# A change to a kernel

A Trainium2 kernel in raw Bass. Each change is traced through the code before it is run; then its result is given, and at the end why.

## The inputs

From the reference program:

~~~python
kernel_name = 'mk_gnn_resnorm_d4_gnn_r8_927f0b'
~~~

The reference program's inputs, by name, type and shape:

~~~text
x: float32 [12500, 64]
src: int32 [200000]
dst: int32 [200000]
edge_attr_64: float32 [200000, 64]
L0_gnn_W: float32 [64, 256]
L0_gnn_att_src: float32 [4, 64]
L0_gnn_att_dst: float32 [4, 64]
L0_gnn_bias: float32 [256]
L0_gnn_Wl: float32 [256, 64]
L0_gnn_bl: float32 [64]
L2_gnn_We_w: float32 [64, 64]
L2_gnn_We_b: float32 [64]
L2_gnn_eps: float32 [1, 1]
L2_gnn_W1: float32 [64, 128]
L2_gnn_b1: float32 [128]
L2_gnn_W2: float32 [128, 64]
L2_gnn_b2: float32 [64]
L3_gnn_Wl1: float32 [128, 64]
L3_gnn_bl1: float32 [128]
L3_gnn_Wr1: float32 [128, 64]
L3_gnn_Wl2: float32 [32, 128]
L3_gnn_bl2: float32 [32]
L3_gnn_Wr2: float32 [32, 128]
L3_gnn_Wl3: float32 [128, 32]
L3_gnn_bl3: float32 [128]
L3_gnn_Wr3: float32 [128, 32]
L3_gnn_Wl4: float32 [64, 128]
L3_gnn_bl4: float32 [64]
L3_gnn_Wr4: float32 [64, 128]
~~~

## The kernel

This version passes the check below. Parts that the changes do not touch are left out, as marked.

~~~python
import math
from contextlib import ExitStack
import concourse.bass as bass
from concourse import mybir
F32 = mybir.dt.float32
BF16 = mybir.dt.bfloat16
F16 = mybir.dt.float16
I16 = mybir.dt.int16
I32 = mybir.dt.int32
ALU = mybir.AluOpType
ACT = mybir.ActivationFunctionType
X_AXIS = mybir.AxisListType.X
P = 128
N_NODES = 12500
N_EDGES = 200000
D = 64
H = 4
HID = 128
LAT = 32
TILES = -(-N_NODES // P)
TAIL = N_NODES - (TILES - 1) * P
NPAD = TILES * P
C = 4
GE = P * C
SLOTS = 8
ROUNDS = -(-N_EDGES // (GE * SLOTS))
GROUPS = ROUNDS * SLOTS
FULL_GROUPS = N_EDGES // GE
EDGE_TAIL_P = (N_EDGES - FULL_GROUPS * GE) // C
TB = 7
BLOCKS = TILES // TB
HALF = TB * P // 2
NEG_SLOPE = 0.2
# ... lines 34 to 40 stand in the diff
STEPS = KT // TB
CHUNK = 8
CHUNKS = KT * P // CHUNK
PER_TILE = P // CHUNK
WIDE_ROW = TILES * CHUNK
# ... lines 46 to 48 left out
AHEAD = 5
# ... lines 50 to 52 left out
UNIT = (TILES + 1) * LAT
# ... lines 54 to 57 left out
        self.eng, self.sem, self.base, self.it, self.per, self.n = eng, sem, 0, 0, 0, 0
# ... lines 59 to 72 left out
def build(nc, x, edge_attr, src_r, dst_r, dst_b, src_c, dst_c, w, out):
    ctx = ExitStack()
    with ctx:
        def sb(name, shape, dt=F32):
            return ctx.enter_context(nc.sbuf_tensor(name, shape, dt))
        def sem(name):
            return ctx.enter_context(nc.semaphore(name))
# ... lines 80 to 86 stand in the diff
            dict(name="sage4", parts=3, n=D, row=3 * D),
        ]
        slots_free = {parts: sem(f"slots_free_{parts}") for parts in (1, 3)}
        gathered = {parts: [sem(f"gathered_{parts}_{s}") for s in range(SLOTS)] for parts in (1, 3)}
        for ps in passes:
            dt = F32 if ps["parts"] == 1 else BF16
            ps["table"] = nc.dram_tensor(f"table_{ps['name']}", (NPAD, ps["row"]), dt, kind="Internal").ap()
            ps["table_tiles"] = ps["table"].rearrange("(t p) w -> p t w", p=P)
            ps["slots_free"], ps["gathered"] = slots_free[ps["parts"]], gathered[ps["parts"]]
            if ps["parts"] == 1:
                for key in ("first_hot", "first_agg", "first_acc", "rest_hot", "rest_agg", "rest_acc"):
                    ps[key] = sem(f"{key}_{ps['name']}")
# ... lines 99 to 106 stand in the diff
        step_sem = {key: sem(key) for key in step_users}
        def block_count(key, name, b):
            return b + (step_users[key].index(name) * BLOCKS + 1)
        tables_before, xp_before, stored = [], [], PAIRS
# ... lines 111 to 117 stand in the diff
        pair_hot, pair_agg, pair_acc = sem("pair_hot"), sem("pair_agg"), sem("pair_acc")
# ... lines 119 to 131 left out
        dstb_free = sem("dstb_free")
        dstb_loaded = [sem(f"dstb_loaded_{s}") for s in range(2)]
        edges_loaded = [sem(f"edges_loaded_{s}") for s in range(SLOTS)]
# ... lines 135 to 140 left out
        chain_sem, late_chain_sem = sem("vector_step"), sem("vector_late_step")
        branch_ready, max_free, max_loaded, max_gathered = sem("branch_ready"), sem("max_free"), sem("max_loaded"), sem("max_gathered")
        max_diag, max_spread = sem("max_diag"), sem("max_spread")
        max_step = [sem(f"max_step_{q}") for q in range(4)]
        out_done = sem("out_done")
# ... lines 146 to 156 stand in the diff
                at, taken[0] = taken[0], taken[0] + cols
# ... lines 158 to 164 stand in the diff
        NODE = sb("NODE", [P, TILES])
# ... lines 166 to 168 left out
        IDENT = sb("IDENT", [P, P])
        ZEROS = sb("ZEROS", [P, GATW], BF16)
        ZERO = ZEROS[:, 0:P]
# ... lines 172 to 192 stand in the diff
        SRC16 = arena((COLS + ROUND_COLS) // 2, dt=I16, at=INDEX_AT)
        taken[0] = 0
        STAGE = arena(TILES * P, dt=BF16)
        MARKS = arena(8 * 512, dt=BF16)
# ... lines 197 to 218 left out
        GAINS = sb("GAINS", [P, STEPS], I32)
        rangev = sb("rangev", [P, 2 * H])
        WIDE = sb("WIDE", [P, 1], I32)
        big = sb("big", [P, TB * H * D])
# ... lines 223 to 230 stand in the diff
            slots = slots if ps["parts"] == 1 else slots.bitcast(BF16)
            ps["buf"] = slots.rearrange("p (s c w) -> p s c w", s=SLOTS, c=C)
            if k + 1 < len(passes) and passes[k + 1]["parts"] == 3:
                ps["rows"] = table_rows[:, 0:TB * passes[k + 1]["row"]].rearrange("p (t w) -> p t w", t=TB)
# ... lines 235 to 242 left out
        onehot_ring = onehots[:, :, :].rearrange("p q v -> p (q v)").bitcast(BF16)
        small = sb("small", [P, 8, TB * H])
        used = [0]
        def early(rows, cols):
            at = used[0]
            used[0] += cols
            return ACC[0:rows, at:at + cols]
        TOP = early(P, TILES * H).rearrange("p (t h) -> p t h", t=TILES)
# ... lines 251 to 256 stand in the diff
        biasb = early(P, 2 * P).rearrange("p (a k) -> p a k", a=2)
        BD = early(P, 2 * P).rearrange("p (a k) -> p a k", a=2)
        bl = early(P, D)
        WeT = early(D, 2 * D).rearrange("p (a k) -> p a k", a=2)
# ... lines 261 to 266 left out
        MST = sb("MST", [P, 2, D])
        CV = sb("CV", [P, D])
        Web = sb("Web", [P, D])
        epsb = sb("epsb", [P, 1])
# ... lines 271 to 290 left out
        ps_gat = ps_exp_all[:, 64:64 + TB * D]
        ps_exp = ps_exp_all[:, 0:C * 2 * H].rearrange("p (c k) -> p c k", c=C)
        def units(lo, cols):
            return ARENA[:, lo * UNIT:lo * UNIT + (TILES + 1) * cols].rearrange("p (t k) -> p t k", k=cols)
# ... lines 295 to 300 stand in the diff
            (att[:, 1, :], w["L0_gnn_att_dst"].rearrange("h d -> (h d)").partition_broadcast(D)),
# ... lines 302 to 323 left out
        def upper_halves(ap):
            dims = ["a", "b", "c", "d"][:len(ap.shape) - 1]
            lead = " ".join(dims[:-1] + [""]) if len(dims) > 1 else ""
            last = dims[-1]
# ... lines 328 to 331 left out
        def wide(eng):
            return eng.value_load(WIDE[0:1, 0:1], min_val=0, max_val=1)
        def settle(eng):
            eng.sem_inc(waits_passed, 1)
# ... lines 336 to 368 left out
        def begin_step(eng, turns, b):
            gain, share, base, _, upto = turns
# ... lines 371 to 373 left out
        def cold_rounds(eng, turns, r0, cold_round):
            gain, share, base, first, upto = turns
# ... lines 376 to 379 left out
            first, upto = eng.snap(first, min_val=0, max_val=ROUNDS), eng.snap(upto, min_val=0, max_val=ROUNDS)
# ... lines 381 to 403 left out
        def _(sp):
            for dst, src in const_loads:
# ... lines 406 to 446 stand in the diff
                sp.dma_start(src_raw, src_c).then_inc(raw_loaded, 16)
# ... lines 448 to 470 left out
            def feed_dense(k):
                ps = passes[k]
                row, before = ps["row"], tables_before[k - 1]
                half = len(PIECES) // 2
                if ps["name"] == "dev":
                    sp.wait_ge(build_over, 1)
                    for q in range(2):
# ... lines 478 to 480 left out
                        sp.dma_start(XP_flat[:, :], ps["nodes"][:, q * SRC_HALF * row:(q + 1) * SRC_HALF * row]).then_inc(xp_loaded, 16)
# ... lines 482 to 487 left out
                per = 2 if passes[k - 1]["name"] in STORING else 1
                def load_nodes(e, c):
# ... lines 490 to 498 stand in the diff
                        load_nodes(b * 2 + 1, b + STEPS)
# ... lines 500 to 509 left out
            with sp.If(wide(sp) > 0):
# ... lines 511 to 517 stand in the diff
                if passes[k]["parts"] == 1:
# ... lines 519 to 522 left out
        def _(pool):
            pool.iota(COL[:, :], [[1, P]], base=0, channel_multiplier=0, allow_small_or_imprecise_dtypes=True).then_inc(consts_ready, 1)
            pool.iota(TBASE[:, :], [[P, TILES]], base=0, channel_multiplier=0, allow_small_or_imprecise_dtypes=True).then_inc(consts_ready, 1)
            pool.iota(NODE[:, :], [[P, TILES]], base=0, channel_multiplier=1, allow_small_or_imprecise_dtypes=True).then_inc(consts_ready, 1)
# ... lines 527 to 532 left out
            pool.iota(big[:, 0:GROUPS], [[1, GROUPS]], base=0, channel_multiplier=0, allow_small_or_imprecise_dtypes=True).then_inc(group_numbers, 1)
# ... lines 534 to 539 left out
            with pool.If(wide(pool) > 0):
                with pool.Fori(0, GROUPS) as g:
# ... lines 542 to 548 stand in the diff
                    pool.indirect_dma_start(ps["buf"][:, s, c, 0:ps["row"]], None, ps["table"][:, :],
                                            bass.IndirectOffsetOnAxis(idx[:, s, c:c + 1], 0)).then_inc(ps["gathered"][s], 16)
            def gather_all(k):
                ps, order = passes[k], full_order[k]
                pool.wait_ge(table_done, 16 * tables_before[k])
                with pool.Fori(0, ROUNDS) as i:
                    for s in range(SLOTS):
                        pool.wait_ge(ps["slots_free"], i * SLOTS + (order * GROUPS + s + 1))
                        pool.wait_ge(idx_loaded[s], i * 16 + (order * ROUNDS * 16 + 16))
                        settle(pool)
                        gather(ps, s)
            def gather_cold(k):
                ps = passes[k]
                pool.wait_ge(table_done, 16 * tables_before[k])
                with pool.Fori(0, pool.value_load(INFO[0:1, 1:2], min_val=1, max_val=ROUNDS)) as i:
                    for s in range(SLOTS):
                        pool.reg_add(taken_slots, taken_slots, 1)
                        pool.wait_ge(ps["slots_free"], pool.snap(taken_slots, min_val=1, max_val=8 * GROUPS))
# ... lines 567 to 627 left out
        def _(pe):
# ... lines 629 to 644 left out
            for k in range(2):
                last = pe.matmul(ps_agg[:, 0:D], biasb[:, k, :], Wl[:, k, :], start=(k == 0), stop=(k == 1))
            last.then_inc(prep_t, 1)
# ... lines 648 to 650 left out
            with pe.Fori(0, PAIRS) as b:
                pe.wait_ge(score_in, b + 1)
                settle(pe)
                for q in range(2):
                    for j in range(TB):
                        last = pe.transpose(ps_turn[0:D, q * 1024 + j * P:q * 1024 + (j + 1) * P],
                                            big[:, (q * TB + j) * D:(q * TB + j + 1) * D], IDENT[:, :])
                    last.then_inc(score_t, 1)
                for q in range(2):
                    pe.wait_ge(score_c, b * 2 + (q + 1))
                    for j in range(q * TB, (q + 1) * TB):
                        last = pe.matmul(ps_out[:, j * 2 * H:(j + 1) * 2 * H], bigT[0:D, j * P:(j + 1) * P], Wa[:, :], start=True, stop=True)
                last.then_inc(score_mm, 1)
# ... lines 664 to 666 left out
            def pass_tensor(k):
                ps = passes[k]
                gat = ps["name"] == "gat"
                n, parts, buf = ps["n"], ps["parts"], ps["buf"]
                hots = [onehot[0], onehot[1], onehot_rest] if parts == 1 else [onehot_h[0], onehot_h[1], onehot_rest_h]
                def aggregate(hot, s, done):
                    sums = ps_sums[hot]
                    if gat:
# ... lines 675 to 681 stand in the diff
                        for q in range(parts):
                            if gat:
                                lhs, rhs = hots[hot][:, c, :], msg[:, s % 2, c, :]
                            elif parts == 1:
# ... lines 686 to 692 stand in the diff
                    count = pe.snap(rest, min_val=1, max_val=GROUPS * TILES)
# ... lines 694 to 705 left out
                def expand(g, lo, hi):
# ... lines 707 to 709 left out
                    with pe.Fori(lo, hi) as t:
# ... lines 711 to 713 left out
                        for c in range(C):
                            for q in range(3):
                                last = pe.matmul(ps_exp[:, c, :], nodehot[:, c * P:(c + 1) * P],
                                                 VALS[:, bass.ds(t, 1), q, :].rearrange("p a k -> p (a k)"),
                                                 start=False, stop=False)
                        last.then_inc(expand_done, 1)
                    pe.matmul(ps_exp_all[:, 0:C * 2 * H], ZERO[:, :], ZERO[:, 0:C * 2 * H],
                              start=False, stop=True).then_inc(expand_open, 1)
                def one_round(i):
                    for s in range(SLOTS):
                        g = i * SLOTS + s
                        load_spans(pe, spans, s, g)
                        last = (s - 1) % SLOTS, *last_span(pe, spans, s)
# ... lines 727 to 729 left out
                        further_tiles(*last)
                        if gat:
                            fill(6)
# ... lines 733 to 744 stand in the diff
                            pe.wait_ge(ps["first_acc"], g + 1)
# ... lines 746 to 749 left out
                pe.wait_ge(pass_open, full_order[k] + 1)
# ... lines 751 to 756 left out
                def dense(b, late=None):
# ... lines 758 to 760 left out
                    if gat:
                        pe.wait_ge(step_sem["copied"], block_count("copied", "gat", b))
# ... lines 763 to 768 left out
            def build_tensor():
# ... lines 770 to 774 left out
                def count(c, marks, opens, closes):
                    for q in range(2):
                        at = (c % 2) * 1024 + q * 512
                        last = pe.matmul(ps_turn[:, at:at + WIDE_ROW // 2], marks[:, 0:P], marks[:, P + q * (WIDE_ROW // 2):P + (q + 1) * (WIDE_ROW // 2)],
# ... lines 779 to 805 left out
            def dense_unit(k, t, u, srcs):
                ps = passes[k]
                n = 3 * ps["n"]
                XP = XP_flat[:, 0:srcs * n].rearrange("p (b w) -> p b w", b=srcs)
# ... lines 810 to 874 left out
            with pe.If(wide(pe) > 0):
                with pe.Fori(0, GROUPS) as g:
                    pe.wait_ge(max_diag, g + 1)
                    for h in range(H):
                        last = pe.matmul(ps_turn[:, h * GE:(h + 1) * GE], max_ones, max_diags[:, h, :, :].rearrange("p c v -> p (c v)"),
                                         start=True, stop=True)
                    last.then_inc(max_spread, 1)
# ... lines 882 to 892 left out
        def _(act):
            act.dma_start(dst_i, dst_r).then_inc(dst_loaded, 16)
            act.dma_start(X[:, :, :], x.rearrange("(t p) d -> p t d", p=P)).then_inc(x_loaded, 16)
# ... lines 896 to 900 left out
            act.activation(WSELF[:, :, :], WSELF[:, :, :], ACT.Exp).then_inc(self_exp, 1)
            def one_round(i):
                for s in range(SLOTS):
# ... lines 904 to 909 stand in the diff
                    for c in range(C):
# ... lines 911 to 913 left out
                    act.activation(onehots[:, s % 2, :], distance, ACT.Relu, scale=-1.0, bias=ONE[:, :]).then_inc(passes[0]["first_hot"], 1)
            def node_scalar(k, b, blk):
# ... lines 916 to 932 left out
                act.wait_ge(rows_ready[k + 1], b + 1)
                if name == "sage4":
# ... lines 935 to 940 stand in the diff
                    source, cols = ps["rows"], nxt["row"] // 3
                    act.wait_ge(table_done, b * 32 + tables_before[k] * 16)
                    settle(act)
                    for q in range(3):
                        act.activation(source[:, :, q * cols:(q + 1) * cols],
                                       upper_halves(parts_of(TB * cols)[q]).rearrange("p (t k) -> p t k", t=TB), ACT.Copy).then_inc(rows_cut, 1)
                    act.wait_ge(rows_cut, b * 3 + (STORING.index(name) * BLOCKS * 3 + 3))
                    act.sem_inc(rows_free, 1)
                    act.dma_start(nxt["nodes"][:, bass.ds(blk * (TB * nxt["row"]), TB * nxt["row"])], source.rearrange("p t w -> p (t w)")).then_inc(table_done, 16)
                act.dma_start(nxt["table_tiles"][:, bass.ds(blk * TB, TB), :], source).then_inc(table_done, 16)
            def build_scalar():
                stage = act.alloc_register("act_stage")
                act.reg_mov(stage, 0)
                with act.Fori(0, KT) as t:
# ... lines 955 to 957 left out
                    for c in range(PER_TILE):
                        act.wait_ge(chunk_done, t * PER_TILE + (c + 3))
                        settle(act)
                        sums = ps_turn[:, (c % 2) * 1024:(c % 2) * 1024 + 1024].rearrange("p (q k) -> p q k", q=2)[:, :, 0:WIDE_ROW // 2]
                        act.activation(to[:, :, c * CHUNK:(c + 1) * CHUNK].rearrange("p (q b) v -> p q b v", q=2),
                                       sums.rearrange("p q (b v) -> p q b v", v=CHUNK), ACT.Copy).then_inc(chunk_read, 1)
                    act.reg_alu(stage, stage, TILES * P, ALU.bitwise_xor)
# ... lines 965 to 970 stand in the diff
                    sweep(act, one_round, lambda: None, gat_copy, lambda b: node_scalar(0, b, b))
                    build_scalar()
                elif passes[k]["parts"] == 1:
# ... lines 974 to 984 left out
            act.wait_ge(out_done, 16 * BLOCKS)
        def same(dst, src):
            return nc.vector.tensor_scalar(dst, src, 1.0, None, ALU.mult)
        def node_vector(ve, step, k, split, b, blk):
            ps = passes[k]
            name, acc = ps["name"], acc_of[k]
            def blocked(ap):
                return ap[:, bass.ds(blk * TB, TB), :]
            def view(buf, cols):
                return buf.rearrange("p (t k) -> p t k", t=TB) if cols is None else buf[:, 0:TB * cols].rearrange("p (t k) -> p t k", t=TB)
            def bcast(ap, cols):
                return ap.unsqueeze(2).broadcast_to([P, TB, cols])
            def row(ap, cols=D):
# ... lines 998 to 1012 left out
            def store_parts(cols):
                v = parts_of(TB * cols)
                for q in range(2):
                    step(ve.tensor_tensor(v[q + 1], v[q], upper_halves(v[q]), ALU.subtract))
                ve.sem_inc(rows_ready[k + 1], 1)
            if name in STORING:
                if name != "gat":
                    ve.wait_ge(rows_free, b + (STORING.index(name) * BLOCKS + 2))
            y = view(tmp[:, 0, :], D)
# ... lines 1022 to 1029 stand in the diff
                both = view(big, 2 * D)
                if not isinstance(b, int):
                    ve.wait_ge(step_sem["turned"], block_count("turned", "gat", b) + 1)
# ... lines 1033 to 1036 left out
            if name == "dev":
# ... lines 1038 to 1049 left out
                ve.sem_inc(dev_in, 1)
                ve.wait_ge(dev_out, b + 1)
# ... lines 1052 to 1065 stand in the diff
                step(ve.tensor_tensor(y, y, row(b2[:, :]), ALU.add))
                layer_norm(b, y, xb)
                step(same(view(big, D), xb))
                store_parts(D)
            if name == "sage1":
                stack = view(big, 2 * D)
# ... lines 1072 to 1087 left out
            if name == "sage3":
                stack = view(big, 2 * LAT)
# ... lines 1090 to 1097 left out
            if name == "sage4":
# ... lines 1099 to 1102 left out
                ve.sem_inc(rows_ready[k + 1], 1)
        def gat_normalise(ve, step, b):
# ... lines 1105 to 1109 left out
            step(ve.reciprocal(small[:, 5, 0:TB], small[:, 5, 0:TB]))
            step(same(rdeg, small[:, 5, 0:TB]))
# ... lines 1112 to 1118 stand in the diff
        @block.vector
        def _(ve):
# ... lines 1121 to 1124 left out
            rest, spread = ve.alloc_register("ve_rest"), ve.alloc_register("ve_spread")
# ... lines 1126 to 1132 stand in the diff
            dst3 = DST[:, C:].rearrange("p (g c) -> p g c", c=C)
            step(ve.tensor_reduce(extreme[:, 0, :], dst3, X_AXIS, ALU.min))
# ... lines 1135 to 1202 left out
            with ve.Fori(0, PAIRS) as b:
# ... lines 1204 to 1210 left out
                table = score_rows.rearrange("p (t k) -> p t k", t=2 * TB)
# ... lines 1212 to 1226 left out
            step(ve.tensor_scalar(rangev[:, 1:2], rangev[:, 0:1], SCORE_RANGE, None, ALU.is_gt))
# ... lines 1228 to 1234 stand in the diff
                ve.wait_ge(max_step[3], 2)
                ve.sem_inc(max_free, 1)
                with ve.Fori(0, GROUPS) as g:
# ... lines 1238 to 1241 left out
                    ve.tensor_tensor(max_diags, IDENT[:, :].unsqueeze(1).unsqueeze(1).broadcast_to([P, H, C, P]),
                                     slot.unsqueeze(3).broadcast_to([P, H, C, P]), ALU.mult).then_inc(max_diag, 1)
                    ve.wait_ge(max_spread, g + 1)
                    settle(ve)
# ... lines 1246 to 1252 stand in the diff
                        ve.wait_ge(max_step[1], done)
                        ve.tensor_reduce(max_new, max_vals, X_AXIS, ALU.max).then_inc(max_step[2], 1)
                        ve.wait_ge(max_step[2], done)
                        ve.tensor_tensor(TOP[:, bass.ds(t, 1), :], TOP[:, bass.ds(t, 1), :], max_new.unsqueeze(1), ALU.max).then_inc(max_step[3], 1)
                        ve.wait_ge(max_step[3], done + 2)
# ... lines 1258 to 1276 left out
            split(v8, VALS, lambda d, q: d[:, :, q, :])
            ve.wait_ge(self_exp, 1)
            ve.sem_inc(slots_free[1], SLOTS - 1)
# ... lines 1280 to 1286 stand in the diff
                gat = name == "gat"
                acc = acc_of[k]
                oh = [*onehot, onehot_rest] if ps["parts"] == 1 else [*onehot_h, onehot_rest_h]
# ... lines 1290 to 1315 left out
                        ve.sem_inc(ps["slots_free"], 1)
                def spread_dst(i, s, lo, hi):
                    ve.wait_ge(dstb_loaded[s % 2], i * (SLOTS // 2 * 16) + (16 * (s // 2) + 16))
                    settle(ve)
                    with ve.Fori(lo, hi) as t:
                        ve.wait_ge(expand_done, ve.snap(spread, min_val=1, max_val=GROUPS * TILES + 1))
                        ve.tensor_scalar(nodehot[:, :], dstb[:, s % 2, :], NODE[:, bass.ds(t, 1)], None, ALU.is_equal).then_inc(nodehot_ready, 1)
                        ve.reg_add(spread, spread, 1)
                def one_round(i):
                    for s in range(SLOTS):
# ... lines 1326 to 1337 left out
                        ve.tensor_tensor(lg[:, 0, :, :], ps_exp[:, :, 0:H], buf[:, s, :, D:D + H], ALU.add).then_inc(score_sum, 1)
                        ve.tensor_scalar(dst_in[:, s % 2, :], DST[:, bass.ds(g * C + C, C)], TBASE[:, bass.ds(lo, 1)], None, ALU.subtract).then_inc(hot_in, 1)
                        ve.wait_ge(score_sum, g + 1)
                        ve.scalar_tensor_tensor(lg[:, 1, :, :], lg[:, 0, :, :], NEG_SLOPE, lg[:, 0, :, :], ALU.mult, ALU.max).then_inc(score_leaky, 1)
                        ve.wait_ge(score_leaky, g + 1)
                        ve.tensor_tensor(lg[:, 2, :, :], lg[:, 1, :, :], ps_exp[:, :, H:2 * H], ALU.add).then_inc(logit_ready, 1)
                        rest_begin(g, *last_span(ve, spans, s))
# ... lines 1345 to 1351 stand in the diff
                        settle(ve)
# ... lines 1353 to 1362 left out
                if gat:
# ... lines 1364 to 1371 stand in the diff
                    ve.reg_mov(reg, value)
                if gat:
                    ve.reg_mov(spread, 1)
                    ve.wait_ge(score_rows_free, PAIRS + 1)
# ... lines 1376 to 1383 stand in the diff
                if gat:
# ... lines 1385 to 1394 left out
                def late(b):
                    late_step.start(b, LATE_STEPS)
                    node_vector(ve, late_step, k, split, b, b)
                    assert late_step.n == late_step.per
# ... lines 1399 to 1404 stand in the diff
                ve.sem_inc(chunk_read, 2)
# ... lines 1406 to 1425 left out
                number, within, upto, downto, meets = spare
# ... lines 1427 to 1514 left out
            def pass_dense(k):
                ps = passes[k]
# ... lines 1517 to 1522 stand in the diff
                    ve.tensor_copy(idx[:, s, :], SRC16[:, bass.ds(g * C, C)]).then_inc(ps["slots_free"], 1)
                def hot(cols, t):
                    ring = onehot_ring[:, bass.ds(ve.snap(turn, min_val=0, max_val=1024), GE)].rearrange("p (c v) -> p c v", c=C)
# ... lines 1526 to 1617 left out
def kernel(**inputs):
# ... lines 1619 to 1622 left out
    pad = GROUPS * GE - N_EDGES
    src = np.pad(np.asarray(inputs["src"]), (0, pad), constant_values=0).reshape(GROUPS, P, C)
# ... lines 1625 to 1631 stand in the diff
        "dst_c": np.ascontiguousarray(dst[:GROUPS].reshape(GROUPS * C, P).T),
        "dst_b": np.ascontiguousarray(dst.transpose(0, 2, 1)).reshape(GROUPS + 1, GE),
# ... lines 1634 to 1642 left out
~~~

## The check

Each version is built for the chip and then run in the instruction-level simulator with its race detector on. The run must end, and the outputs must be finite and agree with the reference within bounds. A version can fail by a data race, a semaphore race, a deadlock, NaN or inf, wrong values, a read of memory that it has not written, or a refusal by the build. The simulator fills memory that was never written with NaN and refuses most reads of bytes that still belong to an earlier tile.

## Change 1, to the kernel above

~~~diff
--- before.py
+++ after.py
@@ -34,7 +34,8 @@
 SCORE_RANGE = 16.0
 FAR = -3e38
 LN_EPS = 1e-5
-GATW = H * D + H + 1
+MSGW = H * D + D
+GATW = MSGW + H + 1
 GAT_ROW = D + H
 PAIRS = BLOCKS // 2
 KT = 49
@@ -80,7 +81,7 @@
         passes = [
             dict(name="gat", parts=1, n=GATW, row=GAT_ROW),
             dict(name="dev", parts=3, n=2 * D, row=6 * D),
-            dict(name="gine", parts=1, n=2 * D, row=D),
+            dict(name="gine", parts=3, n=D, row=3 * D),
             dict(name="sage1", parts=3, n=D, row=3 * D),
             dict(name="sage2", parts=3, n=LAT, row=3 * LAT),
             dict(name="sage3", parts=3, n=LAT, row=3 * LAT),
@@ -99,8 +100,9 @@
             else:
                 ps["nodes"] = nc.dram_tensor(f"nodes_{ps['name']}", (P, TILES * ps["row"]), BF16, kind="Internal").ap()
         counts = nc.dram_tensor("counts", (KT, P, TILES * P), BF16, kind="Internal").ap()
+        edge_sums = nc.dram_tensor("edge_sums", (P, TILES * D), F32, kind="Internal").ap()
         ranges = nc.dram_tensor("ranges", (P, TB * 2), I32, kind="Internal").ap()
-        STORING = ["gat", "gine", "sage1", "sage2", "sage3"]
+        STORING = ["gat", "dev", "gine", "sage1", "sage2", "sage3"]
         mlp, norm = ["gine", "sage1", "sage3"], ["gat", "dev", "gine", "sage4"]
         step_users = {"stack_ready": ["gat"] + mlp, "turned": ["gat"] + mlp, "copied": ["gat"] + mlp, "hidden": mlp,
                       "relued": mlp, "product": ["gat"] + mlp, "var_ready": norm, "std_ready": norm}
@@ -111,7 +113,7 @@
         for k, ps in enumerate(passes):
             tables_before.append(stored)
             stored += BLOCKS * (2 if ps["name"] in STORING else 1)
-        xp_loads = [0, 2, 0, BLOCKS, BLOCKS, BLOCKS, BLOCKS]
+        xp_loads = [0, 2, BLOCKS, BLOCKS, BLOCKS, BLOCKS, BLOCKS]
         full_order = {k: i for i, k in enumerate(k for k, ps in enumerate(passes) if ps["parts"] == 1)}
         xp_before = [sum(xp_loads[:k]) for k in range(len(passes))]
         table_done = sem("table_done")
@@ -146,11 +148,13 @@
         waits_passed = sem("waits_passed")
         score_mm, score_in, score_rows_free, group_numbers = sem("score_mm"), sem("score_in"), sem("score_rows_free"), sem("group_numbers")
         product_read = sem("product_read")
+        old_x_loaded, edge_sums_stored, edge_sums_loaded = sem("old_x_loaded"), sem("edge_sums_stored"), sem("edge_sums_loaded")
         dev_in, dev_out = sem("dev_in"), sem("dev_out")
         pass_open = sem("pass_open")
         rows_ready = [None] + [sem(f"rows_ready_{k}") for k in range(1, len(passes) + 1)]
-        X = sb("X", [P, TILES, D])
-        ARENA = sb("ARENA", [P, 33602])
+        WHOLE = sb("ARENA", [P, TILES * D + 33602])
+        X = WHOLE[:, 0:TILES * D].rearrange("p (t d) -> p t d", d=D)
+        ARENA = WHOLE[:, TILES * D:TILES * D + 33602]
         taken = [0]
         def arena(cols, shape=None, dt=F32, at=None):
             if at is None:
@@ -158,7 +162,15 @@
             assert at + cols <= 33602
             ap = ARENA[:, at:at + cols]
             return ap if dt is F32 else ap.bitcast(dt)
-        ACC = arena(TILES * GATW)
+        ACC_AT = TILES * D + 33602 - TILES * GATW
+        ACC = WHOLE[:, ACC_AT:ACC_AT + TILES * GATW]
+        gat_taken = [0]
+        def gat_area(cols, dt=F32, at=None):
+            if at is None:
+                at, gat_taken[0] = gat_taken[0], gat_taken[0] + cols
+            assert at + cols <= ACC_AT
+            ap = WHOLE[:, at:at + cols]
+            return ap if dt is F32 else ap.bitcast(dt)
         DEG = sb("DEG", [P, TILES])
         RDEG = sb("RDEG", [P, TILES])
         DST = sb("DST", [P, (GROUPS + 1) * C])
@@ -172,21 +184,24 @@
         SPAN = sb("SPAN", [P, GROUPS + 1, 2], I32)
         SCHED = sb("SCHED", [P, BLOCKS + 2], I32)
         idx = sb("idx", [P, SLOTS, C], I32)
-        dstb = arena(2 * GE, dt=I32).rearrange("p (a e) -> p a e", a=2)
-        gat_slots = arena(SLOTS * C * GAT_ROW)
+        dstb = gat_area(2 * GE, dt=I32).rearrange("p (a e) -> p a e", a=2)
+        gat_slots = gat_area(SLOTS * C * GAT_ROW)
         table_rows = sb("table_rows", [P, TB * 6 * D], BF16)
         onehots = sb("onehots", [P, 2, C * P])
         onehot = [onehots[:, q, :].rearrange("p (c v) -> p c v", c=C) for q in range(2)]
         onehot_h = [onehots[:, q, :].bitcast(BF16)[:, 0:C * P].rearrange("p (c v) -> p c v", c=C) for q in range(2)]
         ONE = sb("ONE", [P, 1])
         dst_in = sb("dst_in", [P, 2, C])
-        nodehot = arena(GE // 2, dt=BF16)
-        msg = arena(2 * C * H * D).rearrange("p (a c k) -> p a c k", a=2, c=C)
-        wparts = arena(2 * C * 3 * (H + 1)).rearrange("p (a c q h) -> p a c q h", a=2, c=C, q=3)
-        lg = arena(3 * C * H).rearrange("p (a c h) -> p a c h", a=3, c=C)
-        VALS = arena(TILES * 3 * H, dt=BF16).rearrange("p (t q k) -> p t q k", t=TILES, q=3)
-        ASRC = arena(TILES * 2 * H).rearrange("p (t k) -> p t k", t=TILES)
-        WSELF = arena(TILES * H).rearrange("p (t h) -> p t h", t=TILES)
+        nodehot = gat_area(GE // 2, dt=BF16)
+        msg = gat_area(2 * C * MSGW).rearrange("p (a c k) -> p a c k", a=2, c=C)
+        wparts = gat_area(2 * C * 3 * (H + 1)).rearrange("p (a c q h) -> p a c q h", a=2, c=C, q=3)
+        lg = gat_area(3 * C * H).rearrange("p (a c h) -> p a c h", a=3, c=C)
+        old_x = gat_area(TB * D).rearrange("p (t d) -> p t d", t=TB)
+        VALS_AT = ACC_AT - TILES * 3 * H
+        assert gat_taken[0] <= VALS_AT and TILES * D + TILES * H <= VALS_AT
+        VALS = gat_area(TILES * 3 * H, dt=BF16, at=VALS_AT).rearrange("p (t q k) -> p t q k", t=TILES, q=3)
+        WSELF = gat_area(TILES * H, at=TILES * D).rearrange("p (t h) -> p t h", t=TILES)
+        ASRC = onehots[:, :, :].rearrange("p q v -> p (q v)")[:, 0:TILES * 2 * H].rearrange("p (t k) -> p t k", t=TILES)
         XP_AT, RING_AT, SLOTS_AT, INDEX_AT = 4 * UNIT, 4 * UNIT + 9408, 4 * UNIT + 9408 + 6272, 4 * UNIT + 9408 + 6272 + 4096
         XP_flat = arena(9408, dt=BF16, at=XP_AT)
         RING = arena(6272, dt=BF16, at=RING_AT).rearrange("p (b v) -> p b v", b=TILES)
@@ -223,8 +238,7 @@
         dst_i = big[:, 0:GROUPS * C].bitcast(I32)
         bigT = sb("bigT", [P, TB * H * D])
         for k, ps in enumerate(passes):
-            wide = {"gine": 2 * D}.get(ps["name"], ps["row"])
-            n_buf = SLOTS * C * wide // (1 if ps["parts"] == 1 else 2)
+            n_buf = SLOTS * C * ps["row"] // (1 if ps["parts"] == 1 else 2)
             at = RING_AT + 3136 if ps["name"] == "dev" else SLOTS_AT
             slots = gat_slots if k == 0 else arena(n_buf, at=at)
             assert k == 0 or at + n_buf <= INDEX_AT
@@ -251,6 +265,8 @@
         max_diags = early(P, H * GE).rearrange("p (h c v) -> p h c v", h=H, c=C)
         max_vals = early(P, H * GE).rearrange("p (h e) -> p h e", h=H)
         max_mask, max_ones, max_new = early(P, GE), early(P, P), early(P, H)
+        max_dstb = early(P, GE).bitcast(I32)
+        max_rows = early(P, C * GAT_ROW).rearrange("p (c w) -> p c w", c=C)
         W = early(D, H * D)
         att = early(D, 2 * H * D).rearrange("p (a k) -> p a k", a=2)
         biasc = early(P, 2)
@@ -295,6 +311,7 @@
         acc_of = [ACC[:, :].rearrange("p (t k) -> p t k", k=GATW)] + [
             units({"dev": 0, "gine": 0, "sage1": 0, "sage2": 3, "sage3": 1, "sage4": 0}[ps["name"]], ps["n"]) for ps in passes[1:]]
         Q2, Z, Q4 = units(2, LAT), units(0, LAT), units(2, D)
+        ESUM = ARENA[:, 2 * UNIT:2 * UNIT + TILES * D].rearrange("p (t d) -> p t d", d=D)
         const_loads = [
             (W[:, :], w["L0_gnn_W"]),
             (att[:, 0, :], w["L0_gnn_att_src"].rearrange("h d -> (h d)").partition_broadcast(D)),
@@ -406,41 +423,23 @@
                 sp.dma_start(dst, src).then_inc(loaded, 16)
             def feed(k):
                 ps = passes[k]
-                order = full_order[k]
                 def load_dst(s, g):
                     sp.wait_ge(dstb_free, g + 1)
                     sp.dma_start(dstb[:, s % 2, :], dst_b[bass.ds(g, 1), :].rearrange("a e -> (a e)").partition_broadcast(P)).then_inc(dstb_loaded[s % 2], 16)
                 def load_idx(s, g):
-                    sp.wait_ge(ps["slots_free"], g + (order * GROUPS + 1))
+                    sp.wait_ge(ps["slots_free"], g + 1)
                     sp.dma_start(idx[:, s % SLOTS, :], src_r[:, bass.ds(g * C, C)]).then_inc(idx_loaded[s % SLOTS], 16)
-                def one(i, s, edges):
-                    g = i * SLOTS + s
-                    load_idx(s, g)
-                    if ps["name"] == "gine":
-                        if not edges:
-                            sp.sem_inc(edges_loaded[s], 16)
-                        else:
-                            sp.dma_start(ps["buf"][0:edges, s, :, D:2 * D],
-                                         edge_attr[bass.ds(g * GE, edges * C), :].rearrange("(p c) d -> p c d", c=C)).then_inc(edges_loaded[s], 16)
-                if ps["name"] == "gat":
-                    load_dst(0, 0)
-                    for s in range(AHEAD):
-                        load_idx(s, s)
-                    with sp.Fori(0, ROUNDS - 1) as i:
-                        for s in range(SLOTS):
-                            load_idx(s + AHEAD, i * SLOTS + (s + AHEAD))
-                            load_dst(s + 1, i * SLOTS + (s + 1))
+                load_dst(0, 0)
+                for s in range(AHEAD):
+                    load_idx(s, s)
+                with sp.Fori(0, ROUNDS - 1) as i:
                     for s in range(SLOTS):
-                        if s + AHEAD < SLOTS:
-                            load_idx(s + AHEAD, (ROUNDS - 1) * SLOTS + s + AHEAD)
-                        load_dst(s + 1, (ROUNDS - 1) * SLOTS + s + 1)
-                else:
-                    with sp.Fori(0, ROUNDS - 1) as i:
-                        for s in range(SLOTS):
-                            one(i, s, P)
-                    for s in range(SLOTS):
-                        g = (ROUNDS - 1) * SLOTS + s
-                        one(ROUNDS - 1, s, P if g < FULL_GROUPS else EDGE_TAIL_P if g == FULL_GROUPS else 0)
+                        load_idx(s + AHEAD, i * SLOTS + (s + AHEAD))
+                        load_dst(s + 1, i * SLOTS + (s + 1))
+                for s in range(SLOTS):
+                    if s + AHEAD < SLOTS:
+                        load_idx(s + AHEAD, (ROUNDS - 1) * SLOTS + s + AHEAD)
+                    load_dst(s + 1, (ROUNDS - 1) * SLOTS + s + 1)
             def build_sync(sp):
                 sp.wait_ge(arena_open, 1)
                 sp.dma_start(dst_raw, dst_c).then_inc(raw_loaded, 16)
@@ -490,9 +489,13 @@
                     sp.wait_ge(table_done, e * (16 * per) + 16 * (before + per))
                     settle(sp)
                     sp.dma_start(XP_flat[:, bass.ds(c * (TB * row), TB * row)], ps["nodes"][:, bass.ds(c * (TB * row), TB * row)]).then_inc(xp_loaded, 16)
-                if passes[k - 1]["parts"] == 1:
-                    with sp.Fori(0, BLOCKS) as b:
-                        load_nodes(b, b)
+                if passes[k - 1]["name"] == "dev":
+                    with sp.Fori(0, STEPS) as b:
+                        load_nodes(b, b + STEPS)
+                    with sp.Fori(0, STEPS) as b:
+                        load_nodes(b + STEPS, b)
+                    sp.wait_ge(rows_ready[k], BLOCKS)
+                    sp.dma_start(ESUM.rearrange("p t d -> p (t d)"), edge_sums).then_inc(edge_sums_loaded, 16)
                 else:
                     with sp.Fori(0, STEPS) as b:
                         load_nodes(b * 2, b)
@@ -511,7 +514,7 @@
                 with sp.Fori(0, GROUPS) as g:
                     sp.wait_ge(max_free, g + 1)
                     sp.dma_start(idx[:, 0, :], src_r[:, bass.ds(g * C, C)]).then_inc(max_loaded, 16)
-                    sp.dma_start(dstb[:, 0, :], dst_b[bass.ds(g, 1), :].rearrange("a e -> (a e)").partition_broadcast(P)).then_inc(max_loaded, 16)
+                    sp.dma_start(max_dstb, dst_b[bass.ds(g, 1), :].rearrange("a e -> (a e)").partition_broadcast(P)).then_inc(max_loaded, 16)
             feed(0)
             build_sync(sp)
             for k in range(1, len(passes)):
@@ -542,7 +545,7 @@
                     pool.wait_ge(max_loaded, g * 32 + 32)
                     settle(pool)
                     for c in range(C):
-                        pool.indirect_dma_start(passes[0]["buf"][:, 0, c, :], None, passes[0]["table"][:, :],
+                        pool.indirect_dma_start(max_rows[:, c, :], None, passes[0]["table"][:, :],
                                                 bass.IndirectOffsetOnAxis(idx[:, 0, c:c + 1], 0)).then_inc(max_gathered, 16)
             def gather(ps, s):
                 for c in range(C):
@@ -675,7 +678,7 @@
                         upper = upper_halves([*(onehots[:, q, :] for q in range(2)), onehot_rest_flat][hot])
                         for c in range(C):
                             for q in range(3):
-                                pe.matmul(sums[:, H * D:H * D + (H if q else H + 1)], upper[:, c * P:(c + 1) * P],
+                                pe.matmul(sums[:, MSGW:MSGW + (H if q else H + 1)], upper[:, c * P:(c + 1) * P],
                                           upper_halves(wparts[:, s % 2, c, q, 0:H if q else H + 1]),
                                           start=(c == 0 and q == 0), stop=(c == C - 1 and q == 2))
                     for c in range(C):
@@ -686,7 +689,7 @@
                                 lhs, rhs = hots[hot][:, c, :], buf[:, s, c, 0:n]
                             else:
                                 lhs, rhs = hots[hot][:, c, :], buf[:, s, c, q * n:(q + 1) * n]
-                            last = pe.matmul(sums[:, 0:H * D if gat else n], lhs, rhs, start=(c == 0 and q == 0), stop=(c == C - 1 and q == parts - 1))
+                            last = pe.matmul(sums[:, 0:MSGW if gat else n], lhs, rhs, start=(c == 0 and q == 0), stop=(c == C - 1 and q == parts - 1))
                     last.then_inc(done, 1)
                 def further_tile(prev):
                     pe.reg_add(rest, rest, 1)
@@ -733,12 +736,10 @@
                             pe.wait_ge(messages_ready, g * 2 + 2)
                             settle(pe)
                             pe.wait_ge(ps["first_hot"], g + 2)
+                            pe.wait_ge(edges_loaded[s], i * 16 + 16)
                         else:
                             pe.wait_ge(ps["gathered"][s], i * (16 * C) + (full_order[k] * ROUNDS + 1) * 16 * C)
                         settle(pe)
-                        if ps["name"] == "gine":
-                            pe.wait_ge(edges_loaded[s], i * 16 + 16)
-                            settle(pe)
                         if not gat:
                             pe.wait_ge(ps["first_hot"], g + 1)
                             settle(pe)
@@ -904,6 +905,7 @@
                     act.wait_ge(logit_ready, i * SLOTS + (s + 2))
                     act.activation(wparts[:, s % 2, :, 0, 0:H], lg[:, 2, :, :], ACT.Exp).then_inc(weight_ready, 1)
                     g = i * SLOTS + s
+                    act.dma_start(msg[:, s % 2, :, H * D:MSGW], edge_attr[bass.ds(g * GE, GE), :].rearrange("(p c) d -> p c d", c=C)).then_inc(edges_loaded[s], 16)
                     act.wait_ge(passes[0]["first_hot"], g + 1)
                     settle(act)
                     act.wait_ge(hot_in, g + 1)
@@ -935,6 +937,9 @@
                     act.dma_start(out[bass.ds(blk * (TB * P), TB * P), :].rearrange("(t p) d -> p t d", p=P),
                                   X[:, bass.ds(blk * TB, TB), :]).then_inc(out_done, 16)
                     return
+                if name == "gat":
+                    act.dma_start(edge_sums[:, bass.ds(blk * (TB * D), TB * D)].rearrange("p (t d) -> p t d", t=TB),
+                                  acc_of[0][:, bass.ds(blk * TB, TB), H * D:MSGW]).then_inc(edge_sums_stored, 16)
                 nxt = passes[k + 1]
                 source = X[:, bass.ds(blk * TB, TB), :]
                 if name in STORING:
@@ -965,6 +970,9 @@
             def gat_copy(b, late):
                 late()
                 act.wait_ge(step_sem["turned"], block_count("turned", "gat", b))
+                act.wait_ge(product_read, b + 1)
+                settle(act)
+                act.dma_start(old_x, x.rearrange("(t p) d -> p t d", p=P)[:, bass.ds(b * TB, TB), :]).then_inc(old_x_loaded, 16)
                 act.activation(bigT[:, :], ps_turn[:, 0:TB * H * D], ACT.Copy).then_inc(step_sem["copied"], 1)
             for k in range(len(passes)):
                 if k == 0:
@@ -1022,8 +1030,10 @@
             a = blocked(acc)
             xb = blocked(X)
             if name == "gat":
+                xb = a[:, :, 0:D]
                 ve.wait_ge(step_sem["product"], block_count("product", ps["name"], b))
-                step(ve.tensor_tensor(y, view(ps_gat, D), xb, ALU.add))
+                ve.wait_ge(old_x_loaded, b * 16 + 16)
+                step(ve.tensor_tensor(y, view(ps_gat, D), old_x, ALU.add))
                 ve.sem_inc(product_read, 1)
                 step(ve.tensor_tensor(y, y, row(CV[:, :]), ALU.add))
                 layer_norm(b, y, xb)
@@ -1052,14 +1062,15 @@
                 step(ve.tensor_tensor(v, v, y, ALU.mult))
                 step(ve.tensor_tensor(y, v, xb, ALU.add))
                 layer_norm(b, y, xb)
-                ve.sem_inc(rows_ready[k + 1], 1)
+                step(same(view(big, D), xb))
+                store_parts(D)
             if name == "gine":
                 stack = view(big, 2 * D)
                 u = view(tmp[:, 2, :], D)
                 step(ve.tensor_tensor(u, row(Web[:, :]), bcast(DEG[:, bass.ds(blk * TB, TB)], D), ALU.mult))
                 step(ve.tensor_tensor(u, u, a[:, :, 0:D], ALU.add))
                 step(ve.scalar_tensor_tensor(stack[:, :, 0:D], xb, epsb[:, :], u, ALU.mult, ALU.add))
-                step(same(stack[:, :, D:2 * D], a[:, :, D:2 * D]))
+                step(same(stack[:, :, D:2 * D], blocked(ESUM)))
                 ve.sem_inc(step_sem["stack_ready"], 1)
                 ve.wait_ge(step_sem["product"], block_count("product", ps["name"], b))
                 step(ve.tensor_tensor(y, view(ps_out, D), xb, ALU.add))
@@ -1112,7 +1123,7 @@
             sums = a[:, :, 0:H * D].rearrange("p t (h d) -> p t h d", h=H)
             b4 = big[:, :].rearrange("p (t h d) -> p t h d", t=TB, h=H)
             dd = small[:, 6, 0:TB * H].rearrange("p (t h) -> p t h", t=TB)
-            step(ve.tensor_scalar(dd, a[:, :, H * D:H * D + H], 1e-16, None, ALU.add))
+            step(ve.tensor_scalar(dd, a[:, :, MSGW:MSGW + H], 1e-16, None, ALU.add))
             step(ve.reciprocal(dd, dd))
             step(ve.tensor_tensor(b4, sums, dd.unsqueeze(3).broadcast_to([P, TB, H, D]), ALU.mult))
             ve.sem_inc(step_sem["stack_ready"], 1)
@@ -1126,7 +1137,6 @@
             step(ve.memset(ZEROS[:, :], 0.0))
             step(ve.memset(ONE[:, :], 1.0))
             step(ve.memset(BD[:, :, :], 0.0))
-            step(ve.memset(wparts[:, :, :, :, H:H + 1], 1.0))
             step(ve.memset(DST[:, 0:C], -1.0))
             ve.wait_ge(dst_loaded, 16)
             step(ve.tensor_copy(DST[:, C:], dst_i))
@@ -1228,7 +1238,7 @@
             step(ve.tensor_copy(WIDE[:, :], rangev[:, 1:2]))
             ve.sem_inc(branch_ready, 1)
             with ve.If(wide(ve) > 0):
-                slot = passes[0]["buf"][:, 0, :, D:D + H].rearrange("p c h -> p h c")
+                slot = max_rows[:, :, D:D + H].rearrange("p c h -> p h c")
                 ve.reg_mov(rest, 0)
                 ve.memset(max_ones, 1.0).then_inc(max_step[3], 1)
                 same(TOP, a_src).then_inc(max_step[3], 1)
@@ -1246,7 +1256,7 @@
                     with ve.Fori(lo, hi) as t:
                         ve.reg_add(rest, rest, 1)
                         done = ve.snap(rest, min_val=1, max_val=GROUPS * TILES)
-                        ve.tensor_scalar(max_mask, dstb[:, 0, :], NODE[:, bass.ds(t, 1)], FAR, ALU.not_equal, ALU.mult).then_inc(max_step[0], 1)
+                        ve.tensor_scalar(max_mask, max_dstb, NODE[:, bass.ds(t, 1)], FAR, ALU.not_equal, ALU.mult).then_inc(max_step[0], 1)
                         ve.wait_ge(max_step[0], done)
                         ve.tensor_tensor(max_vals, ps_turn[:, :].rearrange("p (h e) -> p h e", h=H),
                                          max_mask.unsqueeze(1).broadcast_to([P, H, GE]), ALU.add).then_inc(max_step[1], 1)
@@ -1280,7 +1290,7 @@
             ve.sem_inc(rows_free, 2)
             ve.sem_inc(product_read, 1)
             ve.sem_inc(dstb_free, 2)
-            node_steps = {"gat": 7, "dev": 19, "gine": 17, "sage1": 6, "sage2": 5, "sage3": 6, "sage4": 11}
+            node_steps = {"gat": 7, "dev": 22, "gine": 17, "sage1": 6, "sage2": 5, "sage3": 6, "sage4": 11}
             def pass_vector(k):
                 ps = passes[k]
                 name, n, buf = ps["name"], ps["n"], ps["buf"]
@@ -1345,7 +1355,7 @@
                         spread_dst(i, s + 1, *next_span(ve, spans, s))
                         ve.wait_ge(weight_ready, g + 1)
                         ve.tensor_tensor(weights[1], weights[0], upper_halves(weights[0]), ALU.subtract).then_inc(weight_rest, 1)
-                        ve.tensor_tensor(msg[:, s % 2, :, :].rearrange("p c (h d) -> p c h d", h=H),
+                        ve.tensor_tensor(msg[:, s % 2, :, 0:H * D].rearrange("p c (h d) -> p c h d", h=H),
                                          buf[:, s, :, 0:D].unsqueeze(2).broadcast_to([P, C, H, D]),
                                          weights[0].unsqueeze(3).broadcast_to([P, C, H, D]), ALU.mult).then_inc(messages_ready, 1)
                         ve.wait_ge(ps["first_acc"], g + 1)
@@ -1364,8 +1374,10 @@
                     step(ve.tensor_tensor(acc[:, :, 0:H * D].rearrange("p t (h d) -> p t h d", h=H),
                                           X[:, :, :].unsqueeze(2).broadcast_to([P, TILES, H, D]),
                                           WSELF[:, :, :].unsqueeze(3).broadcast_to([P, TILES, H, D]), ALU.mult))
-                    step(ve.tensor_copy(acc[:, :, H * D:H * D + H], WSELF[:, :, :]))
+                    step(ve.tensor_copy(acc[:, :, MSGW:MSGW + H], WSELF[:, :, :]))
+                    step(ve.memset(acc[:, :, H * D:MSGW], 0.0))
                     step(ve.memset(acc[:, :, GATW - 1:GATW], 0.0))
+                    step(ve.memset(wparts[:, :, :, :, H:H + 1], 1.0))
                 else:
                     step(ve.memset(acc, 0.0))
                 for reg, value in ((rest, 0), (spans[3][0], 0), (spans[3][1], 1)):
@@ -1376,8 +1388,6 @@
                     settle(ve)
                     ve.sem_inc(logit_ready, 1)
                     ve.sem_inc(ps["first_hot"], 1)
-                if name == "gine":
-                    step(ve.tensor_scalar(epsb[:, :], epsb[:, :], 1.0, None, ALU.add))
                 ve.sem_inc(ps["first_acc"], 1)
                 ve.sem_inc(ps["rest_acc"], 1)
                 ve.sem_inc(pass_open, 1)
@@ -1399,6 +1409,8 @@
                 sweep(ve, one_round, finish, dense, late if gat else None)
                 step.close(BLOCKS)
             def build_vector():
+                step(ve.tensor_copy(X, acc_of[0][:, :, 0:D]))
+                ve.wait_ge(edge_sums_stored, 16 * BLOCKS)
                 ve.sem_inc(arena_open, 1)
                 ve.sem_inc(chunk_done, 2)
                 ve.sem_inc(more_free, 2)
@@ -1517,6 +1529,9 @@
                 name, n, acc = ps["name"], ps["n"], acc_of[k]
                 per = node_steps[name]
                 step(ve.memset(acc, 0.0))
+                if name == "gine":
+                    step(ve.tensor_scalar(epsb[:, :], epsb[:, :], 1.0, None, ALU.add))
+                    ve.wait_ge(edge_sums_loaded, 16)
                 r0 = ve.value_load(INFO[0:1, 0:1], min_val=0, max_val=ROUNDS - 1)
                 begin_turns(ve, turns)
                 def take_indices(s, g):
@@ -1625,7 +1640,7 @@
     dst = np.pad(np.asarray(inputs["dst"]), (0, pad + GE), constant_values=NPAD - 1).reshape(GROUPS + 1, P, C)
     arrays = {
         "x": np.pad(np.asarray(inputs["x"]), ((0, NPAD - N_NODES), (0, 0))),
-        "edge_attr": np.asarray(inputs["edge_attr_64"]),
+        "edge_attr": np.pad(np.asarray(inputs["edge_attr_64"]), ((0, pad), (0, 0))),
         "src_r": np.ascontiguousarray(src.transpose(1, 0, 2)).reshape(P, GROUPS * C),
         "dst_r": np.ascontiguousarray(dst[:GROUPS].transpose(1, 0, 2)).reshape(P, GROUPS * C),
         "src_c": np.ascontiguousarray(src.reshape(GROUPS * C, P).T),
~~~

### Trace

1. Hunks in order.
- Constants: `MSGW`=320, `GATW`=325.
- `passes`: gine becomes parts=3, n=64, row=192.
- New DRAM `edge_sums`; "dev" joins `STORING`; `xp_loads[2]`=14.
- New semaphores `old_x_loaded`, `edge_sums_stored`, `edge_sums_loaded`.
- `X` and `ARENA` become slices of one tensor `WHOLE`; `ACC` moves to its end; `gat_area` hands out columns from 0.
- `dstb`, `gat_slots`, `nodehot`, `msg`, `wparts`, `lg`, `VALS`, `WSELF` move to `gat_area`, where `old_x` is added; `ASRC` moves into `onehots`.
- Slot width uses `ps["row"]`; `max_dstb`, `max_rows` and `ESUM` are added.
- SP: `feed` serves gat only; `feed_dense` gets a dev branch plus the `ESUM` load; the wide branch loads `max_dstb`. Pool gathers into `max_rows`.
- PE: weight columns at `MSGW`, message width 320, `edges_loaded` wait moved to gat.
- ACT: edge DMA into `msg`, `edge_sums` store, `old_x` load.
- DVE: gat normalises into `acc`, dev stores parts, gine reads `ESUM`; memsets move; dev step count is 22; `X` is rebuilt in `build_vector`.
- Host: `edge_attr` is padded.

2. Layout in fp32 columns of `WHOLE`. TILES=98, so `X` is 0..6272 and WHOLE has 6272+33602=39874. ACC takes 98*325=31850, so `ACC_AT`=8024. Then `dstb` 0..1024, `gat_slots` 1024..3200 (8*4*68=2176), `nodehot` ..3456, `msg` ..6016 (2*4*320=2560), `wparts` ..6136, `lg` ..6184, `old_x` ..6632. `VALS` is 6848..8024 and `WSELF` 6272..6664. Both asserts hold: 6632 and 6664 are at most 6848. Total SBUF changes only by ZEROS, 64 bf16 columns or 128 bytes. Consequence: `dstb`, `gat_slots`, `nodehot`, `msg`, `wparts` and `lg` all lie inside `X`, and `old_x` overlaps the end of `X` and most of `WSELF`.

3. Is `X` dead before these buffers are written? Its last read in the gat phase is in `pass_vector`: `step(ve.tensor_tensor(acc[:, :, 0:H * D]..., X[:, :, :].unsqueeze(2)..., WSELF...` , about 25088 elements per lane on DVE. The `wparts` memset of ones was moved from the top of the DVE program to after this read, so that write is ordered behind it.

4. `dstb`: who writes it first, and after what? SP runs `feed(0)`, whose first act is `load_dst(0, 0)`: `sp.wait_ge(dstb_free, g + 1)`, that is >=1, then a DMA into `dstb[:, 0, :]`, WHOLE columns 0..512, which is `X` tiles 0..7. The count comes from `ve.sem_inc(dstb_free, 2)`, printed in the DVE body before `def pass_vector(k)`, hence executed before any call of it. At that point the read of step 3 has not been issued. Nothing in `load_dst` mentions `pass_open` or a DVE step.

5. Could an unseen wait hold SP back? `feed(0)` follows `with sp.If(wide(sp) > 0):` directly in the printed lines. A wait placed before that If cannot be on `pass_vector`: in the wide case DVE needs SP's loads in this branch (pool waits `max_loaded`, DVE reads `max_rows`) before it reaches `pass_vector`, so such a wait would hang that branch. In the narrow case the branch is skipped. Therefore SP may issue the load as soon as `dstb_free` is 2.

6. The same question for `gat_slots`. `load_idx(0, 0)` waits `slots_free` >= 1, and `ve.sem_inc(slots_free[1], SLOTS - 1)` raises it to 7, again before `pass_vector`. `gather_all(0)` waits `table_done` 16*PAIRS, `slots_free` 1..7 and `idx_loaded`, then writes slots 0..6 at columns 1024 and up: 272 columns per slot, `X` tiles 16 and up. The printed body has no wait on the acc initialisation. Pool's call site is left out, but step 4 stands without it.

7. Is there any ordering by queue or time? The load is a DMA from SP and the read is on DVE; the two are separate instruction streams, and the Trainium skill's overview says engines synchronise only through semaphores. A DMA has about 2 µs of fixed cost, while 25088 fp32 elements at 0.96 GHz take some 26 µs, so overlap is likely as well as unordered. In the kernel before, `X` was its own tensor and the early release of `dstb_free` and `slots_free` was harmless; the release lines were not moved. This is an unordered write against a read of the same SBUF bytes.

8. Other writers into X. `nodehot`, `lg` and the DVE part of `msg` are written in rounds by DVE after its own initialisation steps. The ACT edge DMA into `msg` follows `act.wait_ge(logit_ready, i * SLOTS + (s + 2))`; the extra logit increment stands after the acc init, and a count of 2 needs the first group's logits. That closes against `X`. In the other direction, PE now waits `edges_loaded[s]` >= i*16+16, one semaphore per slot, before using it.

9. `old_x`: ACT waits `product_read` >= b+1, preset to 1 by DVE and incremented after each read of `old_x`, so block b waits for block b-1. For b=0, WSELF is already consumed. DVE waits `old_x_loaded` b*16+16. Ordered.

10. Wide path: `max_dstb` and `max_rows` are in the ACC area, dead before the acc init. `ASRC` needs 98*8=784 of the 1024 columns of `onehots`. Fine.

11. PSUM: 325 fp32 is 1300 bytes, under the 2048-byte bank. The weight group finishes before the message matmul with `start` clears bits, and no later weight matmul needs them. Fine.

12. Later passes: `ESUM` is 6336..12608 of ARENA, below `XP_AT`=12672; gine's acc ends at 6336. Its load waits `rows_ready[k]` >= 14, after dev's blocks. Dev adds `same` plus two subtracts: 19+3=22. The copy `X` from ACC has disjoint ranges (0..6272 against 8024 up), and `arena_open` follows `edge_sums_stored` 16*14. The host pads `edge_attr`, so its last slice is in bounds.

13. Weighing: the only fault found is the early release. Steps 4 and 5 show the SP load into `dstb` unordered with DVE's read of `X`, on every schedule as far as ordering goes; wrong values would be only its symptom. The forecast is that the race detector reports a data race on `WHOLE` as the gat pass opens.

Verdict before the run: it fails with a data race (chance of passing: 8 in 100).

### Result

The version failed with a data race.

~~~text
RaceCondition: Single-core race (core 0)
READ(ARENA) without proper synchronization with prior op WRITE(ARENA) that updates dstb_loaded_0 to 16, but this READ only waited on dstb_loaded_0 >= 0. The prior op is SDMA packets on HWDGE queue of SP (qSPDynamicHW) engines 0,1,2,3,4,5,6,7,8,9,10,11,12,13,14,15 (#33 on engine 0).
Prior Instruction I-136 :  SP DMACopy wait:S[dstb_free]>=1 out=[dt.int32@ARENA_set:[[39874, 128], [1, 512]]] in=[dt.int32@dst_b_set:[[0, 128], [1, 512]]] queue=qSPDynamicHW mode=Copy oob_is_err=True cce_op=AluOpType.bypass single_packet=False ant_dge_precooked=True  update:S[dstb_loaded_0]+=16
Current Instruction I-10204 : DVE TensorTensor out=[dt.float32@ARENA_set+8024:[[39874, 128], [325, 98], [1, 256]]] in=[dt.float32@ARENA_set:[[39874, 128], [64, 98], [0, 4], [1, 64]], dt.float32@ARENA_set+6272:[[39874, 128], [1, 392], [0, 64]]] op=AluOpType.mult  update:S[vector_step]++1
~~~

## Trying a fix

Steps 4 to 6 found it. I-136 is `load_dst(0, 0)` writing columns 0 to 511 of ARENA after `dstb_free` >= 1. I-10204 reads `X` there, having waited on `dstb_loaded_0` >= 0 only. In this fix both releases, `dstb_free` and `slots_free[1]`, are moved behind the gat initialisation steps.

~~~diff
--- before.py
+++ after.py
@@ -1287,8 +1287,6 @@
             split(v8, VALS, lambda d, q: d[:, :, q, :])
             ve.wait_ge(self_exp, 1)
-            ve.sem_inc(slots_free[1], SLOTS - 1)
             ve.sem_inc(rows_free, 2)
             ve.sem_inc(product_read, 1)
-            ve.sem_inc(dstb_free, 2)
             node_steps = {"gat": 7, "dev": 22, "gine": 17, "sage1": 6, "sage2": 5, "sage3": 6, "sage4": 11}
             def pass_vector(k):
@@ -1379,4 +1377,6 @@
                     step(ve.memset(acc[:, :, GATW - 1:GATW], 0.0))
                     step(ve.memset(wparts[:, :, :, :, H:H + 1], 1.0))
+                    ve.sem_inc(slots_free[1], SLOTS - 1)
+                    ve.sem_inc(dstb_free, 2)
                 else:
                     step(ve.memset(acc, 0.0))
~~~

The SP load and the Pool gathers into slots 0 to 6 now start only after the completed steps that read `X` and `WSELF`. Counts stay 7 and 2, added once, since gat runs once, and no printed wait before the new place needs either, so a deadlock is unlikely. The main risk is a later fault that the race hid: `old_x`, the edge columns of `msg`, or `ESUM` in the gine pass. The printed waits there look closed. Chance of passing: 80 in 100.

The patched version passed the check.

The run passes, so the printed order closes the reported race and no later fault shows in the simulator; the patched version was not run on a chip. The patch cures the fault. It gives up any overlap of the first `dstb` load, index loads and gathers with the gat initialisation. Moving `slots_free[1]` was not tested alone, so the run does not prove that line needed.

## Why change 1 failed

The rule is that a write into a buffer has to be ordered after the last read of any other tensor on the same bytes; where the count that frees the buffer is the only thing the writer waits for, that count has to come after the read. It follows from SBUF being shared by engines that are ordered only through semaphores. Before the change, `X = sb("X", [P, TILES, D])` kept `X` apart from the gat buffers, so the early release was harmless.

A chip could be harmed: the Trainium skill's overview says engines synchronise only through semaphores, so destination numbers can replace node features before they are read (not run).

The trace in hindsight. The forecast was right. Step 4 decided it, resting on the layout of step 2, which recounts correctly. Step 5 argued about left-out lines before the wide branch; the message settles that, since it reports the load as a prior write with which the read is not synchronised. Step 6's race on `gat_slots` is a second, likely pair that the message does not name; Pool's call site is left out. The patched version moves that release as well. Step 7's overlap in time stays unmeasured.

To carry over. When a tensor that had its own space is laid over buffers filled by another queue, check each early release of those buffers against the last read of that tensor: a release that was harmless before may now come too soon.
